# A change to a kernel

A Trainium2 kernel in Tile for eight cores. Each change is traced through the code before it is run; then its result is given, and at the end why.

## The inputs

From the reference program:

~~~python
kernel_name = 'mk_recurrent_d1_jaxref_r8_866521'
~~~

The reference program's inputs, by name, type and shape, before any split over the cores:

~~~text
L0_attn_x: bfloat16 [4, 1024, 128]
L0_attn_w_qkv: bfloat16 [384, 128]
L0_attn_b_qkv: bfloat16 [384]
L0_attn_w_lepe: bfloat16 [128, 1, 3]
L0_attn_b_lepe: bfloat16 [128]
L0_ffn_g_shared: bfloat16 [128]
L0_ffn_W1_s: bfloat16 [2, 128, 512]
L0_ffn_b1_s: bfloat16 [2, 512]
L0_ffn_W2_s: bfloat16 [2, 512, 128]
L0_ffn_b2_s: bfloat16 [2, 128]
L0_ffn_g_routed: bfloat16 [128]
L0_ffn_W1_r: bfloat16 [8, 128, 512]
L0_ffn_b1_r: bfloat16 [8, 512]
L0_ffn_W2_r: bfloat16 [8, 512, 128]
L0_ffn_b2_r: bfloat16 [8, 128]
L0_ffn_centroids: bfloat16 [128, 8]
~~~

## The kernel

This version passes the check below. Parts that the changes do not touch are left out, as marked.

~~~python
import numpy as np
import ml_dtypes
from contextlib import ExitStack
from concourse import bass, mybir
AF = mybir.ActivationFunctionType
ALU = mybir.AluOpType
AX = mybir.AxisListType
F32 = mybir.dt.float32
BF16 = mybir.dt.bfloat16
I32 = mybir.dt.int32
C = 128
NK = 8
NQ = 4
NH = 16
NG = 4
NR = 8
CAP = 64
SHIFT = 80.0
CAP_MAX = CAP + 0.5
RS_MAX = 2e31
AVW = 5
def input_shard_spec():
    return {"L0_attn_x": (("core_a", "core_b"), None, None)}
def _tables():
# ... lines 25 to 48 left out
    con = np.concatenate([np.eye(128), np.triu(np.ones((128, 128)), 1), np.tile(np.arange(1, CAP + 1), (128, 1))], axis=1)
    return out, ind, con.astype(ml_dtypes.bfloat16)
def kernel(tc, ins, outs):
# ... lines 52 to 58 left out
    def after(a, b):
        tc.add_manual_dep(a.ins, b.ins.name, mybir.DependencyInfo(mybir.DependencyClass.NoSync, mybir.DependencyReason.DATA), reason="order")
    def order(*insts):
        for a, b in zip(insts[1:], insts):
            after(a, b)
    pid = nc.sync.partition_id()
    half = pid % 2
    oth = 1 - half
    es = ExitStack()
    with es:
        P = es.enter_context(tc.sbuf_pool(name="const", bufs=1))
        W2 = es.enter_context(tc.sbuf_pool(name="work", bufs=2))
        PP = es.enter_context(tc.sbuf_pool(name="pp", bufs=6))
        PA = es.enter_context(tc.psum_pool(name="pa", bufs=1))
        es_ps = es.enter_context(ExitStack())
        PS = es_ps.enter_context(tc.psum_pool(name="ps", bufs=3))
        def sbank(shape, dt, name):
            return PS.tile(shape, dt, name=name, tag="s")
        def abank(shape, dt, name):
            return PA.tile(shape, dt, name=name, tag="a")
        def mbank(shape, dt, name):
            return PA.tile(shape, dt, name=name, tag="m")
        x_sb = P.tile([128, NK, C], BF16, name="x_sb")
        xf = x[0, :, :]
        nc.sync.dma_start(out=x_sb[:, 0:4, :], in_=xf[bass.ds(half * 512, 512), :].rearrange("(p t) c -> p t c", t=4))
        nc.sync.dma_start(out=x_sb[:, 4:8, :], in_=xf[bass.ds(oth * 512, 512), :].rearrange("(p t) c -> p t c", t=4))
        con = P.tile([128, 256 + CAP], BF16, name="con")
        nc.scalar.dma_start(out=con[:], in_=con_d[:, :])
        ident, tri, iota = con[:, 0:128], con[:, 128:256], con[:, 256:256 + CAP]
        wq_sb = P.tile([128, 3, C], BF16, name="wq_sb")
        nc.scalar.dma_start(out=wq_sb[:], in_=ins["L0_attn_w_qkv"][:, :].rearrange("(s p) c -> p s c", p=128))
        brow = P.tile([128, 256], BF16, name="brow")
        nc.vector.memset(brow[:], 0.0)
        nc.scalar.dma_start(out=brow[0:1, :], in_=ins["L0_attn_b_qkv"][0:256].unsqueeze(0))
        cent = P.tile([128, 8], BF16, name="cent")
        nc.scalar.dma_start(out=cent[:], in_=ins["L0_ffn_centroids"][:, :])
        vrow = P.tile([2, C], BF16, name="vrow")
        b1 = P.tile([64, 512], BF16, name="b1")
        nc.scalar.dma_start(out=b1[8:10, :], in_=ins["L0_ffn_b1_s"][:, :])
        nc.scalar.dma_start(out=vrow[0:1, :], in_=ins["L0_ffn_g_shared"][:].unsqueeze(0))
        nc.sync.dma_start(out=vrow[1:2, :], in_=ins["L0_ffn_g_routed"][:].unsqueeze(0))
        nc.sync.dma_start(out=b1[40:42, :], in_=ins["L0_ffn_b1_s"][:, :])
        w1 = P.tile([128, 10, 512], BF16, name="w1")
        w2 = P.tile([128, 10, 4, C], BF16, name="w2")
        nc.sync.dma_start(out=w1[:, 0:2, :], in_=ins["L0_ffn_W1_s"][:, :, :].rearrange("e c h -> c e h"))
        for j in range(2):
            nc.sync.dma_start(out=b1[32 * j:32 * j + 8, :], in_=ins["L0_ffn_b1_r"][:, :])
        tab = P.tile([128, 194], F32, name="tab")
        nc.sync.dma_start(out=tab[:], in_=tab_d[bass.ds(half, 1), :, :].rearrange("o p f -> (o p) f"))
        nc.sync.dma_start(out=w1[:, 2:6, :], in_=ins["L0_ffn_W1_r"][0:4, :, :].rearrange("e c h -> c e h"))
        nc.sync.dma_start(out=w1[:, 6:10, :], in_=ins["L0_ffn_W1_r"][4:8, :, :].rearrange("e c h -> c e h"))
        lrow = P.tile([128, 5], BF16, name="lrow")
        nc.sync.dma_start(out=lrow[:, 0:3], in_=ins["L0_attn_w_lepe"][:, 0, :])
        nc.sync.dma_start(out=lrow[:, 3:4], in_=ins["L0_attn_b_lepe"][:].unsqueeze(1))
        nc.sync.dma_start(out=lrow[:, 4:5], in_=ins["L0_attn_b_qkv"][256:384].unsqueeze(1))
        nc.sync.dma_start(out=w2[:, 0:2, :, :], in_=ins["L0_ffn_W2_s"][:, :, :].rearrange("e (k h) c -> h e k c", h=128))
        nc.sync.dma_start(out=w2[:, 2:10, :, :], in_=ins["L0_ffn_W2_r"][:, :, :].rearrange("e (k h) c -> h e k c", h=128))
        b2 = P.tile([128, C], BF16, name="b2")
        nc.gpsimd.memset(b2[:], 0.0)
        nc.sync.dma_start(out=b2[0:8, :], in_=ins["L0_ffn_b2_r"][:, :])
        nc.sync.dma_start(out=b2[8:10, :], in_=ins["L0_ffn_b2_s"][:, :])
        indt = P.tile([128, 512], BF16, name="indt")
        nc.gpsimd.memset(indt[:], 0.0)
        nc.sync.dma_start(out=indt[0:3, :], in_=ind_d[bass.ds(half, 1), :, :].rearrange("o p f -> (o p) f"))
        nc.scalar.preload_act_table_set("natural_log_exp_and_others")
        ones0 = P.tile([128, 128], BF16, name="ones0")
        nc.vector.memset(ones0[:], 0.0)
        nc.vector.memset(ones0[0:1, :], 1.0)
        ones = P.tile([128, 128], BF16, name="ones")
        nc.vector.memset(ones[:], 1.0)
        kaug = [P.tile([128, NK, 4, 32], BF16, name=f"kaug{g}") for g in range(NG)]
        qauga = P.tile([128, NG, NQ, 4, 32], BF16, name="qauga")
        qaug = [qauga[:, g, :, :, :] for g in range(NG)]
        kTa = P.tile([128, NG, NK, C], BF16, name="kTa")
        kT = [kTa[:, g, :, :] for g in range(NG)]
        qTa = P.tile([128, NG, 512], BF16, name="qTa")
        qT = [qTa[:, g, :] for g in range(NG)]
        sel = P.tile([128, NQ, NR, 128], BF16, name="sel")
        vaug = P.tile([128, NK, NH + AVW - 1, 9], BF16, name="vaug")
        gate = P.tile([128, NQ, 16], BF16, name="gate")
        gT = P.tile([128, NQ, C], BF16, name="gT")
        def zero(eng, ap):
            eng.memset(ap.bitcast(F32), 0.0)
        zero(nc.vector, sel[:].rearrange("p t e s -> p (t e s)"))
        for g in range(NG):
            nc.gpsimd.memset(qaug[g][:, :, :, 24:32], 0.0)
            nc.gpsimd.memset(kaug[g][:, :, :, 24:32], 1.0)
        nc.gpsimd.memset(gate[:], 1.0)
        nc.gpsimd.memset(vaug[:, :, 0:NH, 8:9], 1.0)
        nc.gpsimd.memset(vaug[:, :, NH:, :], 0.0)
        nc.gpsimd.memset(gT[:], 0.0)
        es_pe = ExitStack()
        es_pe.enter_context(tc.manual_schedule(engines={mybir.EngineType.PE}))
        q_bank = sbank([128, 2, NQ, C], F32, "q_ps")
        q_ps = q_bank[:, 0, :, :]
        def warm(n):
            for _ in range(n):
                i = nc.tensor.matmul(q_bank[:, 1, :, :], lhsT=ones[:], rhs=ones[:].unsqueeze(1).to_broadcast([128, 4, 128]), start=True, stop=True, skip_group_check=True)
            return i
        warm(6)
        xT_ps = abank([128, NQ, C], BF16, "xT_ps")
        for t in range(NQ):
            nc.tensor.transpose(xT_ps[:, t, :], x_sb[:, t, :], ident)
        xT = P.tile([128, NQ, C], BF16, name="xT")
        nc.scalar.copy(xT[:], xT_ps[:])
        wt_ps = mbank([128, 3, C], BF16, "wt_ps")
        for s in range(3):
            nc.tensor.transpose(wt_ps[:, s, :], wq_sb[:, s, :], ident)
        wT = P.tile([128, 384], BF16, name="wT")
        nc.scalar.copy(wT[:], wt_ps[:].rearrange("p s c -> p (s c)"))
        k_ps = sbank([128, NK, C], F32, "k_ps")
        for b in range(2):
            nc.tensor.matmul(k_ps[:, 4 * b:4 * b + 4, :], lhsT=ones0[:], rhs=brow[:, 128:256].unsqueeze(1).to_broadcast([128, 4, 128]), start=True, stop=False, skip_group_check=True)
        nc.tensor.matmul(q_ps, lhsT=ones0[:], rhs=brow[:, 0:128].unsqueeze(1).to_broadcast([128, 4, 128]), start=True, stop=False, skip_group_check=True)
        eps2 = float(np.finfo(np.float32).eps)
        st = P.tile([128, NK, 6], F32, name="st")
        sa = P.tile([128, 12], F32, name="sa")
        sd = P.tile([128, NK], F32, name="sd")
        sv = P.tile([128, NK], F32, name="sv")
        lnv = P.tile([128, 12], F32, name="lnv")
        r = P.tile([128, 12], F32, name="r")
        nb = P.tile([128, 12], F32, name="nb")
        xn = P.tile([128, NK, C], BF16, name="xn")
        xr = P.tile([128, NQ, C], BF16, name="xr")
        xnT = P.tile([128, NK, C], BF16, name="xnT")
        xrS = P.tile([128, NQ, C], BF16, name="xrS")
# ... lines 185 to 194 left out
        nc.scalar.activation(lnv[:], lnv[:], AF.Ln)
        nc.scalar.activation(r[:], lnv[:], AF.Exp, scale=-0.5)
        nb_i = nc.vector.scalar_tensor_tensor(out=nb[:], in0=sa[:], scalar=-0.5, in1=r[:], op0=ALU.mult, op1=ALU.mult)
        for t in range(NK):
            if t == 4:
                nc.gpsimd.tensor_scalar(out=xn[:, t, :], in0=x_sb[:, t, :], scalar1=r[:, t:t + 1], scalar2=nb[:, t:t + 1], op0=ALU.mult, op1=ALU.add)
            elif t < 4:
                xn_i = nc.vector.tensor_scalar(out=xn[:, t, :], in0=x_sb[:, t, :], scalar1=r[:, t:t + 1], scalar2=nb[:, t:t + 1], op0=ALU.mult, op1=ALU.add)
            else:
                nc.scalar.activation(xn[:, t, :], x_sb[:, t, :], AF.Identity, bias=nb[:, t:t + 1], scale=r[:, t:t + 1])
        for t in range(NQ):
            xr_last = nc.gpsimd.tensor_scalar(out=xr[:, t, :], in0=x_sb[:, t, :], scalar1=r[:, 8 + t:9 + t], scalar2=nb[:, 8 + t:9 + t], op0=ALU.mult, op1=ALU.add)
        warm(4)
        vt_ps = mbank([128, 2], BF16, "vt_ps")
        nc.tensor.transpose(vt_ps[:], vrow[:], ident[0:2, 0:2])
        fcols = P.tile([128, 2], F32, name="fcols")
        fc_i = nc.vector.tensor_copy(fcols[:], vt_ps[:])
        lg = mbank([128, 5, 8], F32, "lg")
        for t in range(NQ):
            nc.tensor.matmul(lg[:, t, :], lhsT=xT[:, t, :], rhs=cent[:], start=True, stop=True)
        nc.tensor.matmul(lg[:, 4, :], lhsT=ones[:], rhs=cent[:], start=True, stop=True)
        xt_ps = [sbank([128, 4, C], BF16, "xt_ps"), abank([128, 4, C], BF16, "xt_ps1")]
        for t in range(NK):
            nc.tensor.transpose(xt_ps[t // 4][:, t % 4, :], xn[:, t, :], ident)
        warm(2)
        xnT_i = nc.vector.tensor_copy(xnT[:, 0:4, :], xt_ps[0][:])
        xnT_a = nc.scalar.copy(xnT[:, 4:8, :], xt_ps[1][:])
        k_mm = []
        for t in range(4):
            nc.tensor.matmul(q_ps[:, t, :], lhsT=xnT[:, t, :], rhs=wT[:, 0:128], start=False, stop=True, skip_group_check=True)
        for t in range(NK):
            k_mm.append(nc.tensor.matmul(k_ps[:, t, :], lhsT=xnT[:, t, :], rhs=wT[:, 128:256], start=False, stop=True, skip_group_check=True))
        phk = P.tile([128, NK, NH, 8], F32, name="phk")
        phq = P.tile([128, NQ, NH, 8], F32, name="phq")
        ek = P.tile([128, NK, C], F32, name="ek")
        eq = P.tile([128, NQ, C], F32, name="eq")
        exps = []
        exps.append(nc.scalar.activation(eq[:], q_ps, AF.Exp))
        exps.append(nc.scalar.activation(ek[:], k_ps[:], AF.Exp))
        lcs = P.tile([128, 8], F32, name="lcs")
        sg = P.tile([128, NQ, 8], F32, name="sg")
        m8 = P.tile([128, NQ, 8], F32, name="m8")
        ss = P.tile([128, NQ], F32, name="ss")
        lt = P.tile([128, NQ, 8], F32, name="lt")
        mask = P.tile([128, NQ, 8], BF16, name="mask")
        posm = P.tile([128, NQ, 8], BF16, name="posm")
        d = [nb_i, fc_i, xn_i]
        d.append(nc.vector.tensor_copy(lcs[:], lg[:, 4, :]))
        d.append(nc.vector.tensor_tensor(out=lt[:], in0=lcs[:].unsqueeze(1).to_broadcast([128, NQ, 8]), in1=nb[:, 0:4].unsqueeze(2).to_broadcast([128, NQ, 8]), op=ALU.mult))
        d.append(nc.vector.tensor_tensor(out=sg[:], in0=lg[:, 0:4, :], in1=r[:, 0:4].unsqueeze(2).to_broadcast([128, NQ, 8]), op=ALU.mult))
        d.append(xnT_i)
        d.append(nc.vector.tensor_tensor(out=sg[:], in0=sg[:], in1=lt[:], op=ALU.add))
        sg_i = nc.scalar.activation(sg[:], sg[:], AF.Exp, scale=-1.0)
        order(xnT_a, sg_i, *exps)
        d.append(nc.vector.tensor_scalar_add(sg[:], sg[:], 1.0))
        d.append(nc.vector.reciprocal(sg[:], sg[:]))
        for t in range(NQ):
            d.append(nc.vector.max(out=m8[:, t, :], in_=sg[:, t, :]))
        d.append(nc.vector.tensor_tensor(out=mask[:], in0=sg[:], in1=m8[:, :, 1:2].to_broadcast([128, NQ, 8]), op=ALU.is_ge))
        xr_ps = abank([128, NQ, C], BF16, "xr_ps")
        for t in range(NQ):
            nc.tensor.transpose(xr_ps[:, t, :], xr[:, t, :], ident)
        d.append(nc.vector.tensor_scalar(out=xrS[:], in0=xr_ps[:], scalar1=fcols[:, 0:1], scalar2=None, op0=ALU.mult))
        pos_ps = mbank([128, NQ, 8], F32, "pos_ps")
        pos_i = nc.tensor.matmul(pos_ps[:], lhsT=tri, rhs=mask[:], start=True, stop=True)
        last_warm = warm(3)
        d.append(nc.vector.tensor_reduce(out=ss[:], in_=sg[:], axis=AX.X, op=ALU.add))
        d.append(nc.vector.reciprocal(ss[:], ss[:]))
        d.append(nc.vector.scalar_tensor_tensor(out=posm[:], in0=pos_ps[:], scalar=1.0, in1=mask[:], op0=ALU.add, op1=ALU.mult))
        def build_sel(o):
            return nc.vector.tensor_tensor(out=sel[:, o::2, :, CAP * o:CAP * o + CAP], in0=iota.unsqueeze(1).unsqueeze(1).to_broadcast([128, 2, NR, CAP]), in1=posm[:, o::2, :].unsqueeze(3).to_broadcast([128, 2, NR, CAP]), op=ALU.is_equal)
        nc.gpsimd.tensor_scalar_min(eq[:], eq[:], 1.0)
        nc.gpsimd.tensor_scalar_min(ek[:], ek[:], 1.0)
        d.append(nc.vector.scalar_tensor_tensor(out=phq[:].rearrange("p t h d -> p t (h d)"), in0=q_ps, scalar=1.0, in1=eq[:], op0=ALU.add, op1=ALU.max))
        d.append(build_sel(0))
        hts = [P.tile([128, 4, 512], BF16, name=f"ht{e}") for e in range(2)]
        htr = [P.tile([128, 4, 4 * CAP], BF16, name=f"htr{e}") for e in range(NR)]
        gelus = []
        def bias_mm(out, j, c, e, first=True):
            rs = slice(32 * j, 32 * j + 10)
            return nc.tensor.matmul(out, lhsT=b1[rs, 128 * c:128 * c + 128], rhs=ident[rs, 32 * j + e:32 * j + e + 1].to_broadcast([10, out.shape[-1]]), start=first, stop=False, tile_position=(32 * j, 0), skip_group_check=True)
        def up_bias(e, cp):
            hp = sbank([128, 2, 512], F32, "hp")
            for j in range(2):
                after(bias_mm(hp[:, j, :], j, 2 * cp + j, 8 + e), last_warm)
            return hp
        def up_mm(e, cp, hp):
            for j in range(2):
                c = 2 * cp + j
                nc.tensor.matmul(hp[:, j, :], lhsT=w1[:, e, 128 * c:128 * c + 128], rhs=xrS[:].rearrange("p t c -> p (t c)"), start=False, stop=True, skip_group_check=True)
            return hp
        def up_act(e, cp, hp):
            i = nc.scalar.activation(hts[e][:, 2 * cp:2 * cp + 2, :], hp[:], AF.Gelu)
            if not gelus:
                for x_ in exps:
                    after(i, x_)
            gelus.append(i)
        es_pe.close()
        es.enter_context(tc.manual_schedule(engines={mybir.EngineType.PE, mybir.EngineType.Activation}))
        xg = P.tile([128, NQ, NR, CAP], BF16, name="xg")
        def gather(t):
            o = CAP * (t % 2)
            xg_ps = (abank if t in (1, 2) else mbank)([128, NR, CAP], F32, "xg_ps")
            nc.tensor.matmul(xg_ps[:], lhsT=xr[:, t, :], rhs=sel[:, t, :, o:o + CAP], start=True, stop=True)
            if t in (1, 2):
                nc.scalar.activation(xg[:, t, :, :], xg_ps[:], AF.Copy, scale=fcols[:, 1:2])
            else:
                d.append(nc.vector.tensor_scalar(out=xg[:, t, :, :], in0=xg_ps[:], scalar1=fcols[:, 1:2], scalar2=None, op0=ALU.mult))
        up_act(0, 0, up_mm(0, 0, up_bias(0, 0)))
        up_act(0, 1, up_mm(0, 1, up_bias(0, 1)))
        d.append(build_sel(1))
        hp = up_bias(1, 0)
        gather(2)
        gather(0)
        up_act(1, 0, up_mm(1, 0, hp))
        gather(1)
        gather(3)
        bc0_ps = abank([128, 4], F32, "bc0_ps")
        for c in range(4):
            nc.tensor.matmul(bc0_ps[:, c:c + 1], lhsT=b1[0:8, 128 * c:128 * c + 128], rhs=ident[0:8, 0:1], start=True, stop=True)
        bcol0 = P.tile([128, 4], F32, name="bcol0")
        d.append(nc.vector.tensor_copy(bcol0[:], bc0_ps[:]))
        up_act(1, 1, up_mm(1, 1, up_bias(1, 1)))
        d.append(nc.vector.tensor_tensor(out=sg[:], in0=sg[:], in1=mask[:], op=ALU.mult))
        d.append(nc.vector.tensor_tensor(out=gate[:, :, 0:8], in0=sg[:], in1=ss[:].unsqueeze(2).to_broadcast([128, NQ, 8]), op=ALU.mult))
        d.append(nc.vector.scalar_tensor_tensor(out=phk[:].rearrange("p t h d -> p t (h d)"), in0=k_ps[:], scalar=1.0, in1=ek[:], op0=ALU.add, op1=ALU.max))
        order(*d)
        def up_routed(e):
            hp = sbank([128, 4, 4 * CAP], F32, "hr")
            for b in range((1, 1, 0, 0, 0, 0, 0, 0)[e]):
                nc.tensor.matmul(hp[:, 2 * (b % 2):2 * (b % 2) + 2, :], lhsT=ones[:], rhs=ones[:].unsqueeze(1).to_broadcast([128, 4, 128]), start=True, stop=True, skip_group_check=True)
            for j, c in ((0, 0), (1, 2), (0, 1), (1, 3)) if e else ():
                bias_mm(hp[:, c, :], j, c, e, c % 2 == 0)
            for c in range(4):
                nc.tensor.matmul(hp[:, c, :], lhsT=w1[:, 2 + e, 128 * c:128 * c + 128], rhs=xg[:, :, e, :], start=(e == 0), stop=True, skip_group_check=True)
            if e == 0:
                for c in range(4):
                    gelus.append(nc.scalar.activation(htr[e][:, c, :], hp[:, c, :], AF.Gelu, bias=bcol0[:, c:c + 1]))
            else:
                gelus.append(nc.scalar.activation(htr[e][:], hp[:], AF.Gelu))
        sqq = P.tile([128, NQ, NH, 8], F32, name="sqq")
        nq = P.tile([128, NQ, NH], F32, name="nq")
        nc.gpsimd.tensor_tensor(out=sqq[:], in0=phq[:], in1=phq[:], op=ALU.mult)
        for w in (4, 2):
            nc.gpsimd.tensor_tensor(out=sqq[:, :, :, 0:w], in0=sqq[:, :, :, 0:w], in1=sqq[:, :, :, w:2 * w], op=ALU.add)
        nc.gpsimd.tensor_tensor(out=nq[:], in0=sqq[:, :, :, 0], in1=sqq[:, :, :, 1], op=ALU.add)
        sqk = P.tile([128, NK, NH, 8], F32, name="sqk")
        nk = P.tile([128, NK, NH], F32, name="nk")
        mkb = P.tile([128, NH], BF16, name="mkb")
        up_routed(0)
        up_routed(1)
        nks = [nc.vector.tensor_tensor(out=sqk[:], in0=phk[:], in1=phk[:], op=ALU.mult),
             nc.vector.tensor_reduce(out=nk[:], in_=sqk[:], axis=AX.X, op=ALU.add),
             nc.vector.tensor_reduce(out=mkb[:], in_=nk[:].rearrange("p t h -> p h t"), axis=AX.X, op=ALU.max)]
        def norm_a():
            mk_ps = mbank([16, 128], BF16, "mk_ps")
            nc.tensor.transpose(mk_ps[:], mkb[:], ident)
            mkx = P.tile([16, 1], F32, name="mkx")
            i = nc.vector.tensor_reduce(out=mkx[:], in_=mk_ps[:], axis=AX.X, op=ALU.max)
            return [i, nc.vector.tensor_scalar(out=mkd[:], in0=ident[0:16, 0:16], scalar1=mkx[:], scalar2=1.01 / 8, op0=ALU.mult, op1=ALU.mult)]
        mkd = P.tile([16, 16], BF16, name="mkd")
        z = P.tile([128, NQ, NH], F32, name="z")
        y0 = P.tile([128, NQ, NH], F32, name="y0")
        yi = P.tile([128, NQ, NH], F32, name="yi")
        def norm_b():
            mb_ps = mbank([128, NH], F32, "mb_ps")
            nc.tensor.matmul(mb_ps[:], lhsT=ones[0:16, :], rhs=mkd[:], start=True, stop=True)
            return [nc.vector.tensor_tensor(out=z[:], in0=nq[:], in1=mb_ps[:].unsqueeze(1).to_broadcast([128, NQ, NH]), op=ALU.mult),
                    nc.vector.tensor_scalar(out=y0[:].bitcast(I32), in0=z[:].bitcast(I32), scalar1=0.5, scalar2=float(0x1FBD1DF5), op0=ALU.mult, op1=ALU.add),
                    nc.vector.reciprocal(yi[:], y0[:]),
                    nc.vector.tensor_tensor(out=yi[:], in0=yi[:], in1=z[:], op=ALU.mult),
                    nc.vector.tensor_tensor(out=y0[:], in0=y0[:], in1=yi[:], op=ALU.add)]
        def rope(ph, nt, tco, aug, is_q, g):
            src = ph[:, :, 4 * g:4 * g + 4, :]
            t1 = W2.tile([128, nt, 4, 8], F32, name=f"t1_{nt}")
            t2 = W2.tile([128, nt, 4, 8], F32, name=f"t2_{nt}")
# ... lines 371 to 383 left out
        def dve_k(g):
            return rope(phk, NK, 0, kaug[g], False, g)
        def dve_q(g):
            return rope(phq, NQ, 128, qaug[g], True, g)
        def dve_m(g):
            return nc.vector.tensor_scalar(out=qaug[g][:, :, :, 24], in0=y0[:, :, 4 * g:4 * g + 4], scalar1=-0.5, scalar2=SHIFT, op0=ALU.mult, op1=ALU.add)
        held = {}
        def bank_of(name, shape, dt, bank=mbank):
            if name not in held:
                held[name] = bank(shape, dt, name)
            return held[name]
        def pe_k(g, part, bank=mbank):
            ktp = bank_of(f"ktp{g}", [128, NK, C], BF16, bank)
            for t in range(4 * part, 4 * part + 4):
                nc.tensor.transpose(ktp[:, t, :], kaug[g][:, t, :, :].rearrange("p h d -> p (h d)"), ident)
            if part == 1:
                return nc.vector.tensor_copy(kT[g], ktp[:])
        def pe_q(g, bank=mbank):
            qtp = bank_of(f"qtp{g}", [128, NQ, C], BF16, bank)
            for t in range(NQ):
                nc.tensor.transpose(qtp[:, t, :], qaug[g][:, t, :, :].rearrange("p h d -> p (h d)"), ident)
            return nc.vector.tensor_copy(qT[g], qtp[:].rearrange("p t c -> p (t c)"))
        selT = P.tile([128, NQ, NR, 128], BF16, name="selT")
        def sel_trans(t, b):
            stp = bank_of(f"stp{t}", [128, NR, 128], BF16)
            for e in range(4 * b, 4 * b + 4):
                nc.tensor.transpose(stp[:, e, :], sel[:, t, e, :], ident)
            if b == 1:
                nc.vector.tensor_copy(selT[:, t, :, :], stp[:])
        yg = P.tile([128, NR, 2, C], BF16, name="yg")
        def down(e, tp, bank=mbank):
            y = bank_of(f"y{e // 2}", [128, 2, 2, C], F32, bank)
            for c in range(4):
                nc.tensor.matmul(y[:, e % 2, tp, :], lhsT=htr[e][:, c, 128 * tp:128 * tp + 128], rhs=w2[:, 2 + e, c, :], start=(c == 0), stop=(c == 3))
            if e % 2 == 1 and tp == 1:
                return nc.vector.tensor_copy(yg[:, e - 1:e + 1, :, :], y[:])
        vq, _ = dve_q(0)
        vk, _ = dve_k(0)
        up_routed(2)
        up_routed(3)
        na = norm_a()
        up_routed(4)
        up_routed(5)
        nb_ = norm_b()
        up_routed(6)
        up_routed(7)
        pe_k(0, 0, abank)
        kt_i = pe_k(0, 1, abank)
        dm = [dve_m(g) for g in range(NG)]
        dve_mark = pe_q(0)
        order(d[-1], *nks, *vq, *na, *vk, *nb_, dm[0], kt_i, dve_mark)
        xh = P.tile([128, NQ, C], F32, name="xh")
        wl = P.tile([128, 3, C], BF16, name="wl")
        vecT = P.tile([128, C], BF16, name="vecT")
        lep = P.tile([128, NQ, C], F32, name="lep")
        lepf = P.tile([128, NQ, C], F32, name="lepf")
        facc = P.tile([128, NQ, C], F32, name="facc")
        sh3 = P.tile([128, 2, C], BF16, name="sh3")
        def gate_sel():
            for o in range(2):
                part = sel[:, o::2, :, CAP * o:CAP * o + CAP]
                i = nc.gpsimd.tensor_tensor(out=part, in0=part, in1=gate[:, o::2, 0:8].unsqueeze(3).to_broadcast([128, 2, NR, CAP]), op=ALU.mult)
                after(i, marks[1])
        def gates():
            gp = mbank([16, NQ, C], BF16, "gp")
            for t in range(NQ):
                nc.tensor.transpose(gp[:, t, :], gate[:, t, :], ident)
            return nc.vector.tensor_copy(gT[0:16, :, :], gp[:])
        def xhat():
            for t in range(NQ):
                i = nc.gpsimd.tensor_scalar(out=xh[:, t, :], in0=x_sb[:, t, :], scalar1=r[:, t:t + 1], scalar2=nb[:, t:t + 1], op0=ALU.mult, op1=ALU.add)
                after(i, marks[1])
        def ffn_sum(t, part):
            fp = bank_of("fps", [128, NQ, C], F32)
            if part == 0:
                nc.tensor.matmul(fp[:, t, :], lhsT=gT[:, t, :], rhs=b2[:], start=True, stop=False)
            if part < 2:
                for c in range(4):
                    nc.tensor.matmul(fp[:, t, :], lhsT=hts[part][:, c, 128 * t:128 * t + 128], rhs=w2[:, part, c, :], start=False, stop=False)
            else:
                for e in range(4 * part - 8, 4 * part - 4):
                    nc.tensor.matmul(fp[:, t, :], lhsT=selT[:, t, e, :], rhs=yg[:, e, t // 2, :], start=False, stop=(e == NR - 1))
        def silu_a():
            nc.vector.tensor_tensor(out=facc[:], in0=held["fps"][:], in1=xh[:], op=ALU.add)
        def silu_b():
            sl = P.tile([128, NQ, C], F32, name="sl")
            nc.scalar.activation(sl[:], facc[:], AF.Tanh, scale=0.5)
            nc.vector.scalar_tensor_tensor(out=facc[:], in0=sl[:], scalar=1.0, in1=facc[:], op0=ALU.add, op1=ALU.mult)
            nc.vector.tensor_scalar(out=facc[:], in0=facc[:], scalar1=0.5, scalar2=None, op0=ALU.mult)
            nc.vector.tensor_tensor(out=lepf[:], in0=lep[:], in1=facc[:], op=ALU.mult)
            nc.vector.tensor_tensor(out=lepf[:], in0=lepf[:], in1=x_sb[:, 0:4, :], op=ALU.add)
        wlf = P.tile([128, 5], F32, name="wlf")
        wv = P.tile([128, 3, C], BF16, name="wv")
        vec = P.tile([128, C], BF16, name="vec")
        def lepe_w(last):
            i = nc.vector.tensor_copy(wlf[:], lrow[:])
            after(i, last)
            bl, bv = wlf[:, 3:4], wlf[:, 4:5]
            for d in range(3):
                nc.vector.tensor_scalar(out=wv[:, d, :], in0=wq_sb[:, 2, :], scalar1=wlf[:, d:d + 1], scalar2=None, op0=ALU.mult)
            after(nc.gpsimd.memset(vec[:], 0.0), marks[1])
            nc.vector.tensor_tensor(out=vec[:, 0:1], in0=bv, in1=wlf[:, 0:1], op=ALU.mult)
            nc.vector.tensor_tensor(out=vec[:, 1:2], in0=bv, in1=wlf[:, 2:3], op=ALU.mult)
            tmp = P.tile([128, 1], F32, name="ltmp")
            nc.vector.scalar_tensor_tensor(out=tmp[:], in0=wlf[:, 1:2], scalar=1.0, in1=bv, op0=ALU.add, op1=ALU.mult)
            nc.vector.tensor_tensor(out=vec[:, 2:3], in0=tmp[:], in1=bl, op=ALU.add)
            for i in (nc.gpsimd.tensor_copy(sh3[:, 0, 1:128], xnT[:, 3, 0:127]),
                      nc.gpsimd.tensor_copy(sh3[:, 1, 0:127], xnT[:, 0, 1:128]),
                      nc.gpsimd.tensor_tensor(out=sh3[:, 0, 0:1], in0=xnT[:, 7, 127:128], in1=tab[:, 192:193], op=ALU.mult),
                      nc.gpsimd.tensor_tensor(out=sh3[:, 1, 127:128], in0=xnT[:, 4, 0:1], in1=tab[:, 193:194], op=ALU.mult)):
                after(i, marks[1])
        def lepe_t():
            lp = mbank([128, 4, C], BF16, "lp")
            for d in range(3):
                nc.tensor.transpose(lp[:, d, :], wv[:, d, :], ident)
            nc.tensor.transpose(lp[:, 3, :], vec[:], ident)
            nc.vector.tensor_copy(wl[:], lp[:, 0:3, :])
            nc.vector.tensor_copy(vecT[:], lp[:, 3, :])
        def lepe(t):
            lps = bank_of("lps", [128, NQ, C], F32)
            left = sh3[:, 0, :] if t == 0 else xnT[:, t - 1, :]
            right = sh3[:, 1, :] if t == 3 else xnT[:, t + 1, :]
            nc.tensor.matmul(lps[:, t, :], lhsT=left, rhs=wl[:, 0, :], start=True, stop=False)
            nc.tensor.matmul(lps[:, t, :], lhsT=xnT[:, t, :], rhs=wl[:, 1, :], start=False, stop=False)
            nc.tensor.matmul(lps[:, t, :], lhsT=right, rhs=wl[:, 2, :], start=False, stop=False)
            nc.tensor.matmul(lps[:, t, :], lhsT=indt[:, 128 * t:128 * t + 128], rhs=vecT[:], start=False, stop=True)
            if t == 3:
                nc.vector.tensor_copy(lep[:], lps[:])
        def part(f, *a):
            return lambda: f(*a)
        def rope_after(f, g, i):
            v, _ = f(g)
            after(v[0], i)
        marks = []
        def k_then():
            i = pe_k(1, 1)
            marks.append(i)
            rope_after(dve_k, 2, i)
        def q_then():
            i = pe_q(1)
            rope_after(dve_q, 2, i)
        def gates_then():
            v, _ = dve_k(3)
            after(v[0], gates())
        def q_three():
            marks.append(dve_q(3)[1])
        def warm_m():
            mb = mbank([128, 512], F32, "warm")
            nc.tensor.matmul(mb[:], lhsT=ones[:], rhs=ones[:].unsqueeze(1).to_broadcast([128, 4, 128]), start=True, stop=True)
        def pair(f, *a):
            return [part(f, *a, 0), part(f, *a, 1)]
        chunks = [(pair(pe_k, 1)[:1] + [k_then], 2), ([q_then], 5), ([gates_then], 5), (pair(down, 0), 2),
                  (pair(down, 1) + [q_three], 2), (pair(pe_k, 2), 2), ([part(pe_q, 2), xhat], 5), (pair(down, 2), 2),
                  (pair(down, 3), 2), (pair(pe_k, 3) + [gate_sel], 2), ([lambda: lepe_w(pe_q(3))], 5), (pair(down, 4), 2),
                  (pair(down, 5), 2), ([lepe_t], 5), (pair(down, 6), 2), (pair(down, 7), 2)]
        chunks += [(pair(sel_trans, t), 2) for t in range(NQ)]
        chunks += [([part(lepe, t), part(lepe, t + 1)], 2) for t in (0, 2)]
        steps = [part(ffn_sum, t, q) for t in range(NQ) for q in range(4)]
        chunks += [(steps[i:i + 2], 2) for i in range(0, len(steps), 2)]
        chunks += [([silu_a], 5), ([silu_b], 5)]
        ov = out[:, :, :].rearrange("b s c -> (b s) c").rearrange("(r p t) c -> p r t c", r=8, t=4)
        es_ps.close()
        PS = es.enter_context(tc.psum_pool(name="ps2", bufs=2))
        W = 3
        mines = [P.tile([128, 2 * C + 2], BF16, name=f"mine{ph}") for ph in range(2)]
        everys = [P.tile([128, 8, 2 * C + 2], BF16, name=f"every{ph}") for ph in range(2)]
        rss = P.tile([128, 2, NG, 2, 4], F32, name="rss")
        bad = P.tile([128, 4], F32, name="bad")
        atta = P.tile([128, 2, 2, NH, 8], F32, name="atta")
        atts = [atta[:, ph, :, :, :] for ph in range(2)]
        def combine(ph, c0, c1):
            tl, cs = slice(2 * ph, 2 * ph + 2), slice(c0, c1)
            af = atts[ph].rearrange("p t h d -> p t (h d)")[:, :, cs]
            nc.vector.tensor_tensor(out=af, in0=af, in1=facc[:, tl, cs], op=ALU.mult)
            nc.vector.tensor_tensor(out=mines[ph][:, 0:2 * C].rearrange("p (t c) -> p t c", c=C)[:, :, cs], in0=af, in1=lepf[:, tl, cs], op=ALU.add)
        def send(ph, *cuts):
            every = everys[ph]
            with tc.collective(replica_groups=[list(range(8))], shared_outs=[every[:]], sems=1) as cc:
                (recv,) = cc.sems
                for c0, c1 in cuts:
                    cc.remote_dma_broadcast_einops(every[:, :, c0:c1], mines[ph][:, c0:c1], remote_sem=recv, repeat="R p c -> S p R c")
                cc.wait_inc(recv, 16 * len(cuts), acquire=[every[:]])
        def store(ph):
            nc.sync.dma_start(out=ov[:, :, 2 * ph:2 * ph + 2, :], in_=everys[ph][:, :, 0:2 * C].rearrange("p r (t c) -> p r t c", c=C))
# ... lines 568 to 571 left out
        GB = 2 * NK
        def qk(u):
            sc[u] = sbank([128, W, 2, 256], F32, "s")
            for j in range(2):
                for i, (ph, g, kp, h) in enumerate(units[u]):
                    hs = slice(32 * h, 32 * h + 32)
                    nc.tensor.matmul(sc[u][:, i, j, :], lhsT=kT[g][hs, 2 * kp + j, :], rhs=qT[g][hs, 256 * ph:256 * ph + 256], start=True, stop=True, tile_position=(32 * h, 0))
        def expo(u):
            n = len(units[u])
            pr[u] = PP.tile([128, W, 2, 256], BF16, name="p")
            i = nc.scalar.activation(pr[u][:, 0:n, :, :], sc[u][:, 0:n, :, :], AF.Exp)
            if u == 0:
                for x_ in gelus:
                    after(i, x_)
        def rescale(ph, g, done):
# ... lines 587 to 594 left out
            w = W2.tile([128, 2, 4, 8], F32, name="w")
# ... lines 596 to 602 left out
        def early_flags():
            i = nc.vector.tensor_reduce(out=bad[:, 1:2], in_=posm[:].rearrange("p t e -> p (t e)"), axis=AX.X, op=ALU.max)
            after(i, marks[0])
            nc.vector.tensor_reduce(out=bad[:, 2:3], in_=rss[:].rearrange("p a g t h -> p (a g t h)")[:, 0:8 * (2 * NG - 1)], axis=AX.X, op=ALU.max)
            nc.vector.tensor_scalar(out=bad[:, 2:3], in0=bad[:, 2:3], scalar1=RS_MAX, scalar2=None, op0=ALU.is_ge)
            nc.vector.tensor_scalar(out=bad[:, 1:2], in0=bad[:, 1:2], scalar1=CAP_MAX, scalar2=bad[:, 2:3], op0=ALU.is_gt, op1=ALU.max)
        def side(u):
            if u < len(chunks):
                for f in chunks[u][0]:
                    f()
            else:
                warm_m()
            if u + 1 == len(chunks):
                combine(0, 0, C)
                send(0, (0, 2 * C))
                store(0)
                combine(1, 0, 32 * len(ready))
        todo = []
        def values(u):
            wide = chunks[u][1] if u < len(chunks) else AVW
            todo.extend((W * u + i, u, i) for i in range(len(units[u])))
            while todo:
                b, v, i = todo.pop(0)
                ph, g, kp, h = banks[b]
                if b % GB == 0 and b:
                    avs[ph, g] = abank([128, 2, 4, AVW, 9], F32, "av")
                av = avs[ph, g]
                for j in range(2):
                    for t in range(2):
                        nc.tensor.matmul(av[:, t, h, 0:wide, :], lhsT=pr[v][:, i, j, 128 * t:128 * t + 128], rhs=vaug[:, 2 * kp + j, 4 * g + h:4 * g + h + wide, :], start=(b % GB == 0 and j == 0 and t == 0), stop=(kp == NK // 2 - 1 and j == 1), skip_group_check=True)
                if b % GB == GB - 1:
                    done = u >= len(chunks)
                    rescale(ph, g, done)
                    if ph == 1:
                        if not done:
                            ready.append(g)
                        if g == NG - 2:
                            early_flags()
                            send(1, (0, 96), (C, C + 96))
                    break
            if u + 1 < len(units):
                side(u)
        def v_half(b, bank):
            v_ps = bank([128, 4, C], F32, "v_ps")
            if b == 1:
                for _ in range(6):
                    nc.tensor.matmul(v_ps[:], lhsT=ones[:], rhs=ones[:].unsqueeze(1).to_broadcast([128, 4, 128]), start=True, stop=True, skip_group_check=True)
            for t in range(4):
                nc.tensor.matmul(v_ps[:, t, :], lhsT=xnT[:, 4 * b + t, :], rhs=wT[:, 256:384], start=True, stop=True, skip_group_check=True)
            i = nc.vector.tensor_copy(vaug[:, 4 * b:4 * b + 4, 0:NH, 0:8], v_ps[:].rearrange("p t (h d) -> p t h d", d=8))
            after(i, dve_mark)
            return i
        qk(0)
        qk(1)
        v_half(0, abank)
        v_i = v_half(1, mbank)
        for rest in (dve_k(1)[0], dve_q(1)[0]):
            after(rest[0], v_i)
        avs[0, 0] = abank([128, 2, 4, AVW, 9], F32, "av")
        for u in range(len(units)):
            expo(u)
            if u and u + 1 < len(units):
                qk(u + 1)
            if u:
                values(u - 1)
        values(len(units) - 1)
        send(1, (96, C), (C + 96, 2 * C + 2))
        store(1)
        fl_ps = mbank([1, 8], F32, "fl_ps")
        nc.tensor.matmul(fl_ps[:], lhsT=ones[:, 0:1], rhs=everys[1][:, :, 2 * C], start=True, stop=True)
        fli = P.tile([1, 1], F32, name="fli")
        nc.vector.tensor_reduce(out=fli[:], in_=fl_ps[:], axis=AX.X, op=ALU.add)
        redo = nc.values_load(fli[0:1, 0:1].bitcast(I32), min_val=0, max_val=0x7F800000)
        with tc.If(redo > 0, preferred_fallthrough_block=False):
            one = bass.ds
            xrR = P.tile([128, NQ, C], BF16, name="xrR")
            xr2_ps = abank([128, NQ, C], BF16, "xr2_ps")
            for t in range(NQ):
                nc.tensor.transpose(xr2_ps[:, t, :], xr[:, t, :], ident)
            nc.vector.tensor_scalar(out=xrR[:], in0=xr2_ps[:], scalar1=fcols[:, 1:2], scalar2=None, op0=ALU.mult)
            with tc.For_i(0, NQ, 1) as t:
                f2 = mbank([128, C], F32, "f2")
                nc.tensor.matmul(f2[:], lhsT=gT[:, one(t, 1), :].rearrange("p a c -> p (a c)"), rhs=b2[:], start=True, stop=False)
                for e in range(2):
                    for c in range(4):
                        nc.tensor.matmul(f2[:], lhsT=hts[e][:, c, one(128 * t, 128)], rhs=w2[:, e, c, :], start=False, stop=(e == 1 and c == 3))
                nc.vector.tensor_tensor(out=facc[:, one(t, 1), :], in0=f2[:].unsqueeze(1), in1=xh[:, one(t, 1), :], op=ALU.add)
            bc_ps = abank([128, 4, 8], BF16, "bc_ps")
            for c in range(4):
                nc.tensor.transpose(bc_ps[:, c, :], b1[0:8, 128 * c:128 * c + 128], ident[0:8, 0:8])
            bcol = P.tile([128, 4, 8], F32, name="bcol")
            nc.vector.tensor_copy(bcol[:], bc_ps[:])
            with tc.For_i(0, NR, 1) as e:
                hd = W2.tile([128, 4, 512], BF16, name="hd")
# ... lines 697 to 704 left out
                yw = W2.tile([128, NQ, C], F32, name="yw")
# ... lines 706 to 708 left out
            mx = P.tile([128, NQ, 4], F32, name="mx")
            acc = P.tile([128, 2, 4, 9], F32, name="acc")
            qz = P.tile([128, 4, 512], BF16, name="qz")
            nc.vector.memset(qz[:], 0.0)
            def q_again(g):
                qtp = abank([128, NQ, C], BF16, "qtp_r")
                for t in range(NQ):
                    nc.tensor.transpose(qtp[:, t, :], qauga[:, one(g, 1), t, :, :].rearrange("p a h d -> p (a h d)"), ident)
                for h in range(4):
                    hs = slice(32 * h, 32 * h + 32)
                    nc.vector.tensor_copy(qz[hs, h, :], qtp[hs, :, :].rearrange("p t c -> p (t c)"))
            with tc.For_i(0, NG, 1) as g:
# ... lines 721 to 730 left out
                with tc.For_i(0, 2, 1) as ph:
                    nc.vector.memset(acc[:], 0.0)
                    with tc.For_i(0, NK, 1) as kc:
                        av = abank([128, 2, 4, 9], F32, "av_r")
                        for h in range(4):
                            s_ps = sbank([128, 256], F32, "s_r")
                            nc.tensor.matmul(s_ps[:], lhsT=kTa[:, one(g, 1), one(kc, 1), :].rearrange("p a t c -> p (a t c)"), rhs=qz[:, h, one(256 * ph, 256)], start=True, stop=True)
                            p = PP.tile([128, 256], BF16, name="p_r")
# ... lines 739 to 742 left out
                    rs = W2.tile([128, 2, 4], F32, name="rs")
# ... lines 744 to 751 left out
~~~

## The check

Each version is built for the chip and then run in the instruction-level simulator with its race detector on. The run must end, and the outputs must be finite and agree with the reference within bounds. A version can fail by a data race, a semaphore race, a deadlock, NaN or inf, wrong values, a read of memory that it has not written, or a refusal by the build. The simulator fills memory that was never written with NaN and refuses most reads of bytes that still belong to an earlier tile. Tile gives a tile its slot at its first write; tiles of one tag take their slots in the order in which the code first writes them, while other ready work may be reordered; a deadlock over slots is found when the kernel is built.

## Change 1, to the kernel above

~~~diff
--- before.py
+++ after.py
@@ -89,6 +89,7 @@
         nc.scalar.dma_start(out=wq_sb[:], in_=ins["L0_attn_w_qkv"][:, :].rearrange("(s p) c -> p s c", p=128))
         brow = P.tile([128, 256], BF16, name="brow")
         nc.vector.memset(brow[:], 0.0)
+        nc.vector.memset(brow[0:2, :], 1.0)
         nc.scalar.dma_start(out=brow[0:1, :], in_=ins["L0_attn_b_qkv"][0:256].unsqueeze(0))
         cent = P.tile([128, 8], BF16, name="cent")
         nc.scalar.dma_start(out=cent[:], in_=ins["L0_ffn_centroids"][:, :])
@@ -123,7 +124,9 @@
         nc.scalar.preload_act_table_set("natural_log_exp_and_others")
         ones0 = P.tile([128, 128], BF16, name="ones0")
         nc.vector.memset(ones0[:], 0.0)
-        nc.vector.memset(ones0[0:1, :], 1.0)
+        nc.vector.memset(ones0[0:2, :], 1.0)
+        neg1 = P.tile([128, 1], F32, name="neg1")
+        nc.vector.memset(neg1[:], -1.0)
         ones = P.tile([128, 128], BF16, name="ones")
         nc.vector.memset(ones[:], 1.0)
         kaug = [P.tile([128, NK, 4, 32], BF16, name=f"kaug{g}") for g in range(NG)]
@@ -229,8 +232,18 @@
         ek = P.tile([128, NK, C], F32, name="ek")
         eq = P.tile([128, NQ, C], F32, name="eq")
         exps = []
-        exps.append(nc.scalar.activation(eq[:], q_ps, AF.Exp))
-        exps.append(nc.scalar.activation(ek[:], k_ps[:], AF.Exp))
+        exps.append(nc.scalar.activation(eq[:], q_ps, AF.Exp, bias=neg1[:]))
+        exps.append(nc.scalar.activation(ek[:], k_ps[:], AF.Exp, bias=neg1[:]))
+        def bias_mm(out, j, c, e, first=True):
+            rs = slice(32 * j, 32 * j + 10)
+            return nc.tensor.matmul(out, lhsT=b1[rs, 128 * c:128 * c + 128], rhs=ident[rs, 32 * j + e:32 * j + e + 1].to_broadcast([10, out.shape[-1]]), start=first, stop=False, tile_position=(32 * j, 0), skip_group_check=True)
+        def up_bias(e, cp):
+            hp = sbank([128, 2, 512], F32, "hp")
+            for j in range(2):
+                i = bias_mm(hp[:, j, :], j, 2 * cp + j, 8 + e)
+                if cp or e:
+                    after(i, last_warm)
+            return hp
         lcs = P.tile([128, 8], F32, name="lcs")
         sg = P.tile([128, NQ, 8], F32, name="sg")
         m8 = P.tile([128, NQ, 8], F32, name="m8")
@@ -257,27 +270,18 @@
         d.append(nc.vector.tensor_scalar(out=xrS[:], in0=xr_ps[:], scalar1=fcols[:, 0:1], scalar2=None, op0=ALU.mult))
         pos_ps = mbank([128, NQ, 8], F32, "pos_ps")
         pos_i = nc.tensor.matmul(pos_ps[:], lhsT=tri, rhs=mask[:], start=True, stop=True)
-        last_warm = warm(3)
+        hp00 = up_bias(0, 0)
+        last_warm = warm(2)
         d.append(nc.vector.tensor_reduce(out=ss[:], in_=sg[:], axis=AX.X, op=ALU.add))
         d.append(nc.vector.reciprocal(ss[:], ss[:]))
         d.append(nc.vector.scalar_tensor_tensor(out=posm[:], in0=pos_ps[:], scalar=1.0, in1=mask[:], op0=ALU.add, op1=ALU.mult))
         def build_sel(o):
             return nc.vector.tensor_tensor(out=sel[:, o::2, :, CAP * o:CAP * o + CAP], in0=iota.unsqueeze(1).unsqueeze(1).to_broadcast([128, 2, NR, CAP]), in1=posm[:, o::2, :].unsqueeze(3).to_broadcast([128, 2, NR, CAP]), op=ALU.is_equal)
-        nc.gpsimd.tensor_scalar_min(eq[:], eq[:], 1.0)
-        nc.gpsimd.tensor_scalar_min(ek[:], ek[:], 1.0)
-        d.append(nc.vector.scalar_tensor_tensor(out=phq[:].rearrange("p t h d -> p t (h d)"), in0=q_ps, scalar=1.0, in1=eq[:], op0=ALU.add, op1=ALU.max))
+        d.append(nc.vector.scalar_tensor_tensor(out=phq[:].rearrange("p t h d -> p t (h d)"), in0=eq[:], scalar=1.0, in1=q_ps, op0=ALU.min, op1=ALU.max))
         d.append(build_sel(0))
         hts = [P.tile([128, 4, 512], BF16, name=f"ht{e}") for e in range(2)]
         htr = [P.tile([128, 4, 4 * CAP], BF16, name=f"htr{e}") for e in range(NR)]
         gelus = []
-        def bias_mm(out, j, c, e, first=True):
-            rs = slice(32 * j, 32 * j + 10)
-            return nc.tensor.matmul(out, lhsT=b1[rs, 128 * c:128 * c + 128], rhs=ident[rs, 32 * j + e:32 * j + e + 1].to_broadcast([10, out.shape[-1]]), start=first, stop=False, tile_position=(32 * j, 0), skip_group_check=True)
-        def up_bias(e, cp):
-            hp = sbank([128, 2, 512], F32, "hp")
-            for j in range(2):
-                after(bias_mm(hp[:, j, :], j, 2 * cp + j, 8 + e), last_warm)
-            return hp
         def up_mm(e, cp, hp):
             for j in range(2):
                 c = 2 * cp + j
@@ -300,8 +304,13 @@
                 nc.scalar.activation(xg[:, t, :, :], xg_ps[:], AF.Copy, scale=fcols[:, 1:2])
             else:
                 d.append(nc.vector.tensor_scalar(out=xg[:, t, :, :], in0=xg_ps[:], scalar1=fcols[:, 1:2], scalar2=None, op0=ALU.mult))
-        up_act(0, 0, up_mm(0, 0, up_bias(0, 0)))
+        up_act(0, 0, up_mm(0, 0, hp00))
         up_act(0, 1, up_mm(0, 1, up_bias(0, 1)))
+        bc0_ps = abank([128, 4], F32, "bc0_ps")
+        for c in range(4):
+            nc.tensor.matmul(bc0_ps[:, c:c + 1], lhsT=b1[0:8, 128 * c:128 * c + 128], rhs=ident[0:8, 0:1], start=True, stop=True)
+        bcol0 = P.tile([128, 4], F32, name="bcol0")
+        d.append(nc.vector.tensor_copy(bcol0[:], bc0_ps[:]))
         d.append(build_sel(1))
         hp = up_bias(1, 0)
         gather(2)
@@ -309,15 +318,10 @@
         up_act(1, 0, up_mm(1, 0, hp))
         gather(1)
         gather(3)
-        bc0_ps = abank([128, 4], F32, "bc0_ps")
-        for c in range(4):
-            nc.tensor.matmul(bc0_ps[:, c:c + 1], lhsT=b1[0:8, 128 * c:128 * c + 128], rhs=ident[0:8, 0:1], start=True, stop=True)
-        bcol0 = P.tile([128, 4], F32, name="bcol0")
-        d.append(nc.vector.tensor_copy(bcol0[:], bc0_ps[:]))
         up_act(1, 1, up_mm(1, 1, up_bias(1, 1)))
+        d.append(nc.vector.scalar_tensor_tensor(out=phk[:].rearrange("p t h d -> p t (h d)"), in0=ek[:], scalar=1.0, in1=k_ps[:], op0=ALU.min, op1=ALU.max))
         d.append(nc.vector.tensor_tensor(out=sg[:], in0=sg[:], in1=mask[:], op=ALU.mult))
         d.append(nc.vector.tensor_tensor(out=gate[:, :, 0:8], in0=sg[:], in1=ss[:].unsqueeze(2).to_broadcast([128, NQ, 8]), op=ALU.mult))
-        d.append(nc.vector.scalar_tensor_tensor(out=phk[:].rearrange("p t h d -> p t (h d)"), in0=k_ps[:], scalar=1.0, in1=ek[:], op0=ALU.add, op1=ALU.max))
         order(*d)
         def up_routed(e):
             hp = sbank([128, 4, 4 * CAP], F32, "hr")
@@ -429,6 +433,9 @@
         up_routed(7)
         pe_k(0, 0, abank)
         kt_i = pe_k(0, 1, abank)
+        dummy = sbank([128, 512], F32, "dummy")
+        for _ in range(3):
+            nc.tensor.matmul(dummy[:], lhsT=ones[:], rhs=ones[:].unsqueeze(1).to_broadcast([128, 4, 128]), start=True, stop=True)
         dm = [dve_m(g) for g in range(NG)]
         dve_mark = pe_q(0)
         order(d[-1], *nks, *vq, *na, *vk, *nb_, dm[0], kt_i, dve_mark)
@@ -532,7 +539,7 @@
             nc.tensor.matmul(mb[:], lhsT=ones[:], rhs=ones[:].unsqueeze(1).to_broadcast([128, 4, 128]), start=True, stop=True)
         def pair(f, *a):
             return [part(f, *a, 0), part(f, *a, 1)]
-        chunks = [(pair(pe_k, 1)[:1] + [k_then], 2), ([q_then], 5), ([gates_then], 5), (pair(down, 0), 2),
+        chunks = [(pair(down, 0), 2), (pair(pe_k, 1)[:1] + [k_then], 2), ([q_then], 5), ([gates_then], 5),
                   (pair(down, 1) + [q_three], 2), (pair(pe_k, 2), 2), ([part(pe_q, 2), xhat], 5), (pair(down, 2), 2),
                   (pair(down, 3), 2), (pair(pe_k, 3) + [gate_sel], 2), ([lambda: lepe_w(pe_q(3))], 5), (pair(down, 4), 2),
                   (pair(down, 5), 2), ([lepe_t], 5), (pair(down, 6), 2), (pair(down, 7), 2)]
@@ -644,17 +651,14 @@
                 side(u)
         def v_half(b, bank):
             v_ps = bank([128, 4, C], F32, "v_ps")
-            if b == 1:
-                for _ in range(6):
-                    nc.tensor.matmul(v_ps[:], lhsT=ones[:], rhs=ones[:].unsqueeze(1).to_broadcast([128, 4, 128]), start=True, stop=True, skip_group_check=True)
             for t in range(4):
                 nc.tensor.matmul(v_ps[:, t, :], lhsT=xnT[:, 4 * b + t, :], rhs=wT[:, 256:384], start=True, stop=True, skip_group_check=True)
             i = nc.vector.tensor_copy(vaug[:, 4 * b:4 * b + 4, 0:NH, 0:8], v_ps[:].rearrange("p t (h d) -> p t h d", d=8))
             after(i, dve_mark)
             return i
+        v_half(0, abank)
         qk(0)
         qk(1)
-        v_half(0, abank)
         v_i = v_half(1, mbank)
         for rest in (dve_k(1)[0], dve_q(1)[0]):
             after(rest[0], v_i)
~~~

### Trace

1. Hunks in order.
- `brow` rows 0:2 are set to 1.0 before the bias DMA fills row 0.
- `ones0` has rows 0:2 at 1.0; `neg1` is a new [128,1] F32 column.
- The two exps take `bias=neg1[:]`; `bias_mm` and `up_bias` move up, with the `after` now conditional.
- `hp00 = up_bias(0, 0)` is issued before `warm(2)` (was `warm(3)`); the two GpSimd mins go; `phq` is rewritten.
- `bc0_ps` (tag "a") and `bcol0` move ahead of the gathers; `phk` is rewritten and moved earlier in `d`.
- `dummy` (tag "s") gets three matmuls that nothing reads.
- `pair(down, 0)` goes from chunk 3 to chunk 0.
- `v_half(0, abank)` goes before `qk(0)`; six warming matmuls leave `v_half`.

2. Does the +1 in the bias cancel? `brow` row 0 is the bias and row 1 is 1.0 over all 256 columns; the other rows are 0. `ones0` rows 0 and 1 are 1, so both bias matmuls add b + 1, giving `q_ps` = q + 1 and `k_ps` = k + 1. The exp computes exp(q + 1 - 1), since the Trainium skill's ScalarE page gives func(scale * in + bias), with a [128,1] pointer bias allowed. Then `in0=eq[:], scalar=1.0, in1=q_ps, op0=ALU.min, op1=ALU.max` is max(min(exp q, 1), q + 1), the old formula. The v columns use `wT[:, 256:384]` and never `brow`. The one-row DMA overlaps the second memset on row 0, a tracked write-after-write. Values are kept.

3. Are the rewritten operands legal? `eq` and `ek` are in SBUF; `q_ps` and `k_ps` are the only PSUM inputs of their instructions. Shapes are [128,4,128] and [128,8,128]. `neg1` is written by a full memset before the exps. The mins removed from GpSimd are folded into `op0`, so nothing reads an unclamped value.

4. Does `up_bias(0, 0)` use a name too early? `if cp or e:` is false for (0, 0), so `last_warm` is not looked up; later calls come after its assignment. Rows 0:10 and 32:42 of `b1` are each filled by the printed DMAs.

5. Which "s" slot does `hp00` get? There are three slots: `q_bank`, `k_ps`, `xt_ps`. At `hp00`, `q_bank` is held until `phq` and `warm(2)`, and `k_ps` until `phk`. `xt_ps` is read only by `xnT_i`, which precedes `mask` in `d`, and `mask` precedes the `pos_ps` matmul. So the slot of `xt_ps` is free. `warm(2)` writes `q_bank[:, 1]`, another bank, so the open accumulation in `hp00` is untouched. `up_bias(0, 1)` then takes the slot of `q_bank`, freed by `phq`, which needs only `eq` and earlier entries of `d`.

6. Can the moved `bc0_ps` block? Tag "a" has one slot and now goes `xr_ps`, `bc0_ps`, `xg_ps` for t=2, `xg_ps` for t=1. `xr_ps` is freed by `xrS`. `bcol0` sits in `d` after `phq` and `build_sel(0)`, and it waits for PE work up to `up_mm(0, 1)`, which waits for no entry of `d` later than `phq`. Then `gather(2)` finds the slot free. No cycle. The moved `phk` stands in `d` after the copy of `gather(3)` and does not depend on `hp` of (1, 1), which can use the slot released by the gelu of (0, 1).

7. Does `dummy` disturb anything? It is 2 KiB in a 4 KiB slot, waits for an earlier "hr" tile whose gelu depends on nothing later, and its three matmuls each carry start and stop. MATMULs complete in program order, as the skill's TensorE page states, so the overwrites are ordered. `ones` is filled. `warm_m` also leaves a tile unread, with the same operand shapes.

8. Does `v_half(0, abank)` before `qk(0)` wait on something later? Tag "a" is then held by `ktp0`, released by `kt_i`, whose transposes are already issued. The copy to `vaug` waits for `dve_mark`, also issued. `v_half(1, mbank)` waits for `qtp0`, read by `dve_mark`. All of these lie ahead of it in the written order.

9. Now the chunk order. Tag "m" is in `PA`, with `bufs=1`, so one slot. After `v_half(1, mbank)` is copied out it is free. `values(0)` runs `side(0)`, now `down(0, 0)` and `down(0, 1)`. These call `bank_of(f"y{e // 2}", ...)` with e=0, so `y0` is created in tag "m" and stored in `held`; its first write takes the slot.
- The only reader is under `if e % 2 == 1 and tp == 1:`, that is `down(1, 1)`. With e=0 no copy is made and `y0` stays live.
- `values(1)` runs `side(1)`: `pe_k(1, 0)`, whose `bank` defaults to `mbank`, creates `ktp1` in tag "m". Its first transpose needs the slot of `y0`.
- `side(2)` is `q_then` (`qtp1`, tag "m") and `side(3)` is `gates_then` (`gp`, tag "m").
- `side(4)` is `down(1, 0)` and `down(1, 1)`: the remaining writes of `y0`, then its copy into `yg`.

10. Can `y0` be released before `ktp1` needs it? The release depends on all accessors of `y0`, including the matmuls and copy of `down(1, ...)`. `es.enter_context(tc.manual_schedule(engines={mybir.EngineType.PE, mybir.EngineType.Activation}))` is on `es` and still open, so PE keeps the written order, and the transposes of `ktp1` come before `down(1, 0)`. So `ktp1` waits for `y0`, `y0` waits for the copy, the copy waits for `down(1, 1)`, and `down(1, 1)` stands behind `ktp1` on PE. That closes a cycle.

11. Could another slot break it? Tag "a" is a separate slot, held by `avs[0, 0]`, and `pe_k` is called here without a bank argument. The old order had `pair(down, 0)` and `pair(down, 1)` in adjacent chunks with no tag "m" tile between. The remaining pairs are still adjacent: 2 with 3, 4 with 5, 6 with 7. Only the 0 and 1 pair is split.

12. Do the other moves in `chunks` matter? `marks[0]` is still appended in `k_then`, before `q_three` and `xhat`, so the Python indices hold. The widths 2 and 5 stay within `AVW`.

13. Left-out lines (`rescale`, `rope`, `_tables`) do not touch the argument. The arithmetic change, early bias and moved column bias close cleanly. The split of `down(0)` from `down(1)` over a one-slot tag with PE in written order gives a wait cycle on every schedule. The forecast is a slot deadlock, found when the kernel is built.

Verdict before the run: it deadlocks (chance of passing: 3 in 100).

### Result

The version deadlocked.

~~~text
concourse.bass_interp.DeadlockException: Deadlock detected!
Tile ktp1_665 (needed by I-666, InstMatmult from kernel.py::402) is waiting for a slot of tag 'm' of pool 'pa' (bufs=1); all of that tag's slots are held by y0_635.
If the tiles on a line above must be live at the same time, raise bufs= for their tag or give some of them another tag.
Core 0, ins I-667, InstMatmult from kernel.py::402 deadlocked waiting for instruction I-666, InstMatmult from kernel.py::402 to start in instruction I-667
Core 0, ins I-668, InstMatmult from kernel.py::402 deadlocked waiting for instruction I-667, InstMatmult from kernel.py::402 to start in instruction I-668
Core 0, ins I-670, InstMatmult from kernel.py::402 deadlocked waiting for instruction I-668, InstMatmult from kernels/tile_own_6
~~~

## Trying a fix

Steps 9 and 10 found this fault: I-666, the first transpose of ktp1_665, needs the only "m" slot, still held by y0_635; I-667 and I-668 queue behind it, and the last line is cut. down(1, ...) must finish before ktp1, without postponing pe_k(1) or pe_q(1).

~~~diff
--- before.py
+++ after.py
@@ -540,6 +540,6 @@
         def pair(f, *a):
             return [part(f, *a, 0), part(f, *a, 1)]
-        chunks = [(pair(down, 0), 2), (pair(pe_k, 1)[:1] + [k_then], 2), ([q_then], 5), ([gates_then], 5),
-                  (pair(down, 1) + [q_three], 2), (pair(pe_k, 2), 2), ([part(pe_q, 2), xhat], 5), (pair(down, 2), 2),
+        chunks = [(pair(down, 0) + pair(down, 1), 2), (pair(pe_k, 1)[:1] + [k_then], 2), ([q_then], 5), ([gates_then], 5),
+                  ([q_three], 5), (pair(pe_k, 2), 2), ([part(pe_q, 2), xhat], 5), (pair(down, 2), 2),
                   (pair(down, 3), 2), (pair(pe_k, 3) + [gate_sel], 2), ([lambda: lepe_w(pe_q(3))], 5), (pair(down, 4), 2),
                   (pair(down, 5), 2), ([lepe_t], 5), (pair(down, 6), 2), (pair(down, 7), 2)]
~~~

All writes of y0 and its copy now precede ktp1, so the slot is freed. The 32 chunks and both marks keep their places. A separate chunk for down(1) would push q_then to index 3, likely behind qk(5), which likely first reads qT of group 1; this patch leaves it at index 2. Width 5 at index 4 stays within AVW. The remaining risk is a numeric or race fault that the deadlock hid. Chance of passing: 88 in 100.

The patched version passed the check.

The pass confirms that the slot cycle is gone, and the patch cures it while `down(0)` stays first; it was not run on a chip. Not tested: that "`down(1, ...)` must finish before `ktp1`". That holds only while `down(0)` stays ahead of `pe_k(1)` and `y0` and `ktp1` share the one slot; the message names more buffers or another tag as other ways out, and neither was run. The `qk(5)` limit is a guess at left-out lines. Given up: `down(1)` beside `q_three` at index 4, where the width goes from 2 to 5.

## Why change 1 failed

A tile holds its slot until all its accessors are done, so on an engine kept in written order neither an accessor nor work that an accessor waits for may stand behind the first write of the next tile in the same slot. Here the matmuls of `down(1, ...)` stand there on PE, and the copy into `yg` waits for them. Here the slot count comes from `bufs=1` of pool "pa" and the written order on PE from `tc.manual_schedule`. The original kernel had the same `down` and the same single slot; the adjacent chunks protected it.

On a chip. The build stops while the instructions are being ordered, so no program exists and nothing reaches a chip.

The trace in hindsight. The forecast was right, and steps 9 and 10 decided it. Step 1, "goes from chunk 3 to chunk 0", holds counting from 0, and `side(4)` in step 9 is the fifth chunk.

The patched version keeps every other printed hunk, so its pass supports, in the simulator, what steps 2 to 8 concluded on the shifted bias, the early `hp00`, the moved `bc0_ps`, `dummy` and `v_half`, though none of these was run alone. It also keeps the order of `marks` from step 12; of the widths, only that of index 4 differs. Step 13 set the left-out lines aside, and the cause did not need them.

To carry over. When work items that share one accumulator tile are reordered, find the item that issues the tile's last read, and look for another tile of the same one-slot tag that is first written between the first item and that one. If there is one, no remaining access of the shared tile may stand behind that first write on an engine kept in written order, or wait for work that does.
